# A change to a kernel

A Trainium2 kernel in raw Bass. Each change is traced through the code before it is run; then its result is given, and at the end why.

## The inputs

From the reference program:

~~~python
kernel_name = 'mk_adaln_d1_jaxref_r8_3d26af'
~~~

The reference program's inputs, by name, type and shape:

~~~text
L0_attn_x: float32 [32, 256, 128]
L0_attn_wq: float32 [128, 8, 128]
L0_attn_wk: float32 [128, 8, 128]
L0_attn_wv: float32 [128, 8, 128]
L0_attn_wo: float32 [8, 128, 128]
L0_ffn_Wr: float32 [128, 8]
L0_ffn_br: float32 [8]
L0_ffn_W1: float32 [8, 128, 512]
L0_ffn_b1: float32 [8, 512]
L0_ffn_W2: float32 [8, 512, 128]
L0_ffn_b2: float32 [8, 128]
L0_c: float32 [32, 128]
L0_wmod: float32 [128, 768]
~~~

## The kernel

This version passes the check below. Parts that the changes do not touch are left out, as marked.

~~~python
import math
from contextlib import ExitStack
import numpy as np
import concourse.bass as bass
from concourse import mybir
F32 = mybir.dt.float32
F16 = mybir.dt.float16
BF16 = mybir.dt.bfloat16
I32 = mybir.dt.int32
U32 = mybir.dt.uint32
ALU = mybir.AluOpType
ACT = mybir.ActivationFunctionType
AX = mybir.AxisListType
def adaln_block(nc, x, wq, wk, wv, wo, wr, br, w1, b1, w2, b2, c, wmod, rope_cos, rope_sin, out):
    NB, T, M = x.shape
    H, D = wq.shape[1], wq.shape[2]
    P = 128
    TT = T // P
# ... lines 19 to 21 left out
    WS = 64.0
# ... lines 23 to 25 left out
    K = 2
    F = w1.shape[2]
    FC = F // P
    NTOK = NB * T
    NTT = NB * TT
    TILE = 2 * P
    NTILES = (K * NTOK + E * (TILE - 1)) // TILE
    ENTRIES = NTILES + 1
# ... lines 34 to 39 stand in the diff
        phase = [ctx]
        def sb(name, shape, dt=F32):
            return phase[0].enter_context(nc.sbuf_tensor(name, shape, dt))
        def ps(name, shape, dt=F32):
            return phase[0].enter_context(nc.psum_tensor(name, shape, dt))
        def sem(name):
            return ctx.enter_context(nc.semaphore(name))
        x_all = sb("x_all", [P, NB * TT, M])
        weights = sb("weights", [P, NTT, K])
        token_at = sb("token_at", [P, NTT, K])
# ... lines 50 to 58 left out
        y_rows = nc.dram_tensor("y_rows", [K * NTOK, M], F32).ap()
        mod_dram = nc.dram_tensor("mod_dram", [NB, 2 * M], F32).ap()
        phase[0] = attention = ExitStack()
# ... lines 62 to 69 left out
        mod_t = sb("mod_t", [P, 4, NB])
        mod_rows = sb("mod_rows", [NB, 2 * M])
# ... lines 72 to 74 left out
        guard_a, guard_b = start[0:NB, 0:2 * M], start[0:NB, 2 * M:4 * M]
        c_sb, silu_c, silu_ct = start[0:NB, 4 * M:5 * M], start[0:NB, 5 * M:6 * M], start[:, 6 * M:6 * M + NB]
        b_rows = start[0:E * FC + E, 6 * M + NB:7 * M + NB]
# ... lines 78 to 108 left out
        rows = [sb(f"rows{k}", [P, K, TT, RW]) for k in range(2)]
# ... lines 110 to 121 left out
        top_f = sb("top_f", [P, TT, K])
# ... lines 123 to 127 left out
        one_hot = sb("one_hot", [P, TT * K, E])
# ... lines 129 to 133 left out
        place_k = sb("place_k", [P, TT * K, E])
        place_f = sb("place_f", [P, TT * K])
        place = [sb(f"place{k}", [P, TT * K], I32) for k in range(2)]
# ... lines 137 to 148 left out
        names = """w_in c_in wv_in const_in x_in0 x_in1 ga_in0 ga_in1 consts_ready ones_ready silu_done ct_done
# ... lines 150 to 156 left out
            place_f_done place_ready table_step tail_filled0 tail_filled1 gates_in b_turned b_ready w_ex_in0 w_ex_in1
            ex_hi_done ex_split b_in tile_in0 tile_in1 tile_in2 tile_in3 tile_in4 tile_in5 tile_in6 tile_in7
            places_ready t_done x_hi_done x_split up_done gelu_done hid_hi_done hid_split down_done y_cols_done back_done y_step
            y_stored0 y_stored1 y_stored2 y_stored3 y_stored4 y_stored5 y_stored6 y_stored7 back_in0
            back_in1 back_in2 back_in3 first_done mix_done gated sum_done out_stored0 out_stored1
            out_stored2 out_stored3""".split()
        S = {n: sem(n) for n in names}
        def wait(e, name, value):
            if isinstance(value, int) and value <= 0:
                return
            e.wait_ge(S[name], value)
        counted = {}
        def alone(e, name, value):
            if isinstance(value, int):
                wait(e, name, value)
            else:
                if e not in counted:
                    counted[e] = e.alloc_register("awaited")
                e.reg_mov(counted[e], value)
                e.wait_ge(S["consts_ready"], 1)
                e.wait_ge(S[name], counted[e])
        def iterations(e, body):
            def live(n):
                return [0 <= n + d < NB for d in (2, 1, 0, -1, -2, -3, -4, -5, -6)]
            for n in range(-2, 8):
                body(n // 2, n % 2, live(n))
            with e.Fori(4, NB // 2 - 1) as half:
                for parity in range(2):
                    body(half, parity, [True] * 9)
            for n in range(NB - 2, NB + 6):
                body(n // 2, n % 2, live(n))
# ... lines 188 to 200 left out
        def cap(v, most):
            return min(v, most) if isinstance(v, int) else v
        block = attention.enter_context(nc.Block())
        def fill_tails(e, k):
            e.wait_ge(S["table_step"], 1)
            e.wait_ge(S["filled"], 16 * SPARE)
            for expert in range(k, E, 2):
                end = e.value_load(counts_i[0:1, expert:expert + 1], min_val=0, max_val=NTOK)
                e.dma_start(x_rows[bass.ds(end + expert * REGION, TILE), :].rearrange("(p s) c -> p s c", p=P),
                            filler[:, :, :]).then_inc(S[f"tail_filled{k}"], 16)
            e.wait_ge(S[f"tail_filled{k}"], 16 * E // 2)
        @block.sync
        def _(sp):
            sp.dma_start(c_sb, c).then_inc(S["c_in"], 16)
            sp.dma_start(wmod_sb, wmod).then_inc(S["c_in"], 16)
            sp.dma_start(x_all[:, 0:TT, :], x[0].rearrange("(t p) m -> p t m", p=P)).then_inc(S["x_in0"], 16)
            sp.dma_start(x_all[:, TT:2 * TT, :], x[1].rearrange("(t p) m -> p t m", p=P)).then_inc(S["x_in1"], 16)
# ... lines 218 to 230 left out
            for k in range(2):
                mine = slice(k * E // 2, (k + 1) * E // 2)
# ... lines 233 to 242 left out
            sp.dma_start(mod_dram, mod_rows[:, :]).then_inc(S["mod_stored"], 16)
            sp.wait_ge(S["mod_stored"], 16)
            for parity in range(2):
                sp.dma_start(ga_b[parity][:, :], mod_dram[parity:parity + 1, 0:M].broadcast_to([P, M]))\
                    .then_inc(S[f"ga_in{parity}"], 16)
            xv = x.rearrange("b (t p) m -> p (b t) m", p=P)
            with sp.Fori(1, NB // 2) as half:
                for parity in range(2):
                    sp.wait_ge(S[f"x_in{parity}"], 16 * half)
                    sp.dma_start(x_all[:, bass.ds(half * (2 * TT) + parity * TT, TT), :],
                                 xv[:, bass.ds(half * (2 * TT) + parity * TT, TT), :])\
                        .then_inc(S[f"x_in{parity}"], 16)
            with sp.Fori(1, NB // 2) as half:
                for parity in range(2):
                    row = bass.ds(half * 2 + parity, 1)
                    alone(sp, "x2_done", 4 * half + 2 * parity - 2)
                    sp.wait_ge(S[f"ga_in{parity}"], 16 * half)
                    sp.dma_start(ga_b[parity][:, :], mod_dram[row, 0:M].broadcast_to([P, M]))\
                        .then_inc(S[f"ga_in{parity}"], 16)
            fill_tails(sp, 0)
        @block.gpsimd
        def _(pool):
            pool.memset(ident[:, :], 0.0).then_inc(S["consts_ready"], 1)
            pool.memset(ident_bf[:, :], 0.0).then_inc(S["consts_ready"], 1)
            pool.memset(causal_bf[:, :], 0.0).then_inc(S["consts_ready"], 1)
            pool.wait_ge(S["consts_ready"], 3)
            for tile in (ident, ident_bf):
                pool.affine_select(out=tile[:, :], in_=tile[:, :], compare_op=ALU.not_equal, fill=1.0,
                                   base=0, pattern=[[-1, P]], channel_multiplier=1).then_inc(S["consts_ready"], 1)
            pool.affine_select(out=causal_bf[:, :], in_=causal_bf[:, :], compare_op=ALU.is_ge, fill=MASKED,
# ... lines 273 to 279 stand in the diff
            pool.wait_ge(S["iota_done"], 2)
            pool.affine_select(out=before_bf[:, :], in_=before_bf[:, :], compare_op=ALU.is_ge, fill=1.0,
                               base=0, pattern=[[-1, P]], channel_multiplier=1).then_inc(S["iota_done"], 1)
            pool.memset(filler[:, :, M:RW], SKIP).then_inc(S["iota_done"], 1)
            pool.iota(base_e[:, :], pattern=[[REGION, E]], base=0, channel_multiplier=0,
                      allow_small_or_imprecise_dtypes=True).then_inc(S["iota_done"], 1)
            pool.memset(ones_e[:, :], 1.0).then_inc(S["iota_done"], 1)
            pool.iota(iota_t[:, :], pattern=[[1, ENTRIES]], base=0, channel_multiplier=0,
# ... lines 288 to 302 left out
            def body(half, parity, live):
                n = 2 * half + parity
                _, X, A, B, C, R, N2, RT, ST = live
                other = 1 - parity
                def roots():
                    ssq_in, r = ssq[other], rr[other]
                    wait(pool, "guess_done", 2 * (n + 1))
                    wait(pool, "sq_done", cap(NU * H * n, NU * H * NB))
                    pool.tensor_tensor(out=vx[:, 0:NU * H], in0=ssq_in[:, :], in1=rms_eps[:, :], op=ALU.add)\
                        .then_inc(S["chain_done"], 1)
                    wait(pool, "mv_done", cap(TT * (n + 2), TT * NB))
                    pool.tensor_tensor(out=vx[:, NU * H:NU * H + TT],
                                       in0=mv[other][:, :, 1:2].rearrange("p t o -> p (t o)"), in1=ln_eps[:, :],
                                       op=ALU.add).then_inc(S["chain_done"], 1)
                    wait(pool, "mv2_done", TT * (n - 3))
                    pool.tensor_tensor(out=vx[:, NU * H + TT:NCH],
                                       in0=mv2[parity][:, :, 1:2].rearrange("p t o -> p (t o)"), in1=ln_eps[:, :],
                                       op=ALU.add).then_inc(S["chain_done"], 1)
                    wait(pool, "chain_done", SUMS * (n + 2))
                    pool.tensor_tensor(out=half_vx[:, :], in0=vx[:, :], in1=minus_half[:, :], op=ALU.mult)\
                        .then_inc(S["newton_step"], 1)
                def newton():
                    r = rr[other]
                    wait(pool, "guess_done", 2 * (n + 2))
                    pool.tensor_tensor(out=correction[:, :], in0=guess[:, :], in1=guess[:, :], op=ALU.mult)\
                        .then_inc(S["newton_step"], 1)
                    wait(pool, "newton_step", 4 * (n + 1) + 2)
                    pool.tensor_tensor(out=correction[:, :], in0=correction[:, :], in1=half_vx[:, :], op=ALU.mult)\
                        .then_inc(S["newton_step"], 1)
                    wait(pool, "newton_step", 4 * (n + 1) + 3)
                    pool.tensor_tensor(out=correction[:, :], in0=correction[:, :], in1=three_halves[:, :], op=ALU.add)\
                        .then_inc(S["newton_step"], 1)
                    wait(pool, "newton_step", 4 * (n + 2))
                    wait(pool, "exp_done", cap(2 * H * (n - 2), 2 * H * NB))
                    wait(pool, "xn_ready", cap(TT * n, TT * NB))
                    wait(pool, "xn2_done", TT * (n - 5))
                    pool.tensor_tensor(out=r[:, :], in0=correction[:, :], in1=guess[:, :], op=ALU.mult)\
                        .then_inc(S["rr_done"], 1)
                def add(h):
                    u, heads = h // 2, slice(h % 2 * HH * D, (h % 2 + 1) * HH * D)
                    wait(pool, "rope_done", 2 * NU * n + h + 1)
                    pool.tensor_tensor(out=roped[parity][:, u, heads], in0=roped[parity][:, u, heads],
                                       in1=rope_b[:, u % 2, heads], op=ALU.add).then_inc(S["add_done"], 1)
                def scale_queries(t):
# ... lines 347 to 349 left out
                    r = rr[other][:, t * H:(t + 1) * H].rearrange("p (h o) -> p h o", o=1).to_broadcast([P, H, D])
                    pool.tensor_tensor(out=v, in0=v, in1=r, op=ALU.mult).then_inc(S["qs_done"], 1)
                def gated_residual():
# ... lines 353 to 356 left out
                    pool.tensor_tensor(out=a[:, :, :], in0=a[:, :, :],
                                       in1=ga_b[other][:, :].rearrange("p (o m) -> p o m", o=1)
                                           .to_broadcast([P, TT, M]), op=ALU.mult).then_inc(S["x2_done"], 1)
                    xs = x_all[:, bass.ds(TT * b, TT), :]
                    wait(pool, "x2_done", 2 * b + 1)
                    pool.tensor_tensor(out=xs, in0=xs, in1=a[:, :, :], op=ALU.add).then_inc(S["x2_done"], 1)
                def scatter(t):
                    b = n - 6
                    alone(pool, "place_ready", b + 1)
                    alone(pool, "rows_tagged", b + 1)
                    for j in range(K):
                        at = place[parity][:, t * K + j:t * K + j + 1]
                        pool.indirect_dma_start(
                            out=x_rows, out_offset=bass.IndirectOffsetOnAxis(ap=at, axis=0),
                            in_=rows[parity][:, j, t, :], in_offset=None).then_inc(S[f"scattered{parity}"], 16)
                if A:
                    add(0)
# ... lines 374 to 377 left out
                if A:
                    add(1)
# ... lines 380 to 383 left out
                if ST:
                    b = n - 6
                    wait(pool, "place_e_done", b + 1)
                    pe3 = place_e[:, :, :].rearrange("p t (o e) -> p t o e", o=1).to_broadcast([P, TT, K, E])
                    pool.tensor_tensor(out=place_k[:, :, :].rearrange("p (t j) e -> p t j e", j=K),
                                       in0=one_hot[:, :, :].rearrange("p (t j) e -> p t j e", j=K), in1=pe3,
                                       op=ALU.mult).then_inc(S["place_k_done"], 1)
                if A:
                    add(2)
                if B:
                    scale_queries(1)
                if A:
                    add(3)
                if RT:
                    b = n - 5
                    wait(pool, "route_step", STEPS * b + E_REC)
                    pool.tensor_tensor(out=score[:, :, :], in0=e_lg[:, :, :],
                                       in1=e_rec[:, :].rearrange("p (t o) -> p t o", o=1).to_broadcast([P, TT, E]),
                                       op=ALU.mult).then_inc(S["scored"], 1)
                if ST:
# ... lines 404 to 406 left out
                    w = weights[:, bass.ds(TT * b, TT), :]
                    pool.tensor_tensor(out=w[:, :, 1:2], in0=w[:, :, 0:1],
                                       in1=e_gap[:, :].rearrange("p (t o) -> p t o", o=1), op=ALU.mult)\
                        .then_inc(S["second_weight"], 1)
                if A:
                    add(4)
                if ST:
                    scatter(1)
                if A:
                    add(5)
# ... lines 417 to 428 left out
                if A:
                    add(6)
                if RT:
                    b = n - 5
                    oh = one_hot[:, :, :].rearrange("p (t j) e -> p t j e", j=K)
                    wait(pool, "route_step", STEPS * b + ONE_HOT)
                    wait(pool, "px_done", b)
                    pool.tensor_tensor(out=chosen[:, :, :], in0=oh[:, :, 0, :], in1=oh[:, :, 1, :], op=ALU.add)\
                        .then_inc(S["chose"], 1)
                    wait(pool, "chose", b + 1)
                    pool.tensor_tensor(out=counts[parity][:, :], in0=counts[other][:, :], in1=chosen[:, 0, :],
                                       op=ALU.add).then_inc(S["counted_a"], 1)
                    wait(pool, "counted_a", b + 1)
                    pool.tensor_tensor(out=counts[parity][:, :], in0=counts[parity][:, :], in1=chosen[:, 1, :],
                                       op=ALU.add).then_inc(S["counted"], 1)
                if A:
                    add(7)
                if RT:
                    b = n - 5
                    alone(pool, "rows_copied", b + 1)
                    pool.tensor_copy(rows[other][:, :, :, M:RW].rearrange("p j t o -> p j (t o)"),
                                     token_at[:, bass.ds(TT * b, TT), :].rearrange("p t j -> p j t"))\
                        .then_inc(S["rows_tagged"], 1)
            iterations(pool, body)
            for k in range(2):
                pool.wait_ge(S[f"scattered{k}"], 16 * TT * K * NB // 2)
        @block.scalar
        def _(act):
# ... lines 457 to 459 left out
            for k in range(2):
                nc.scalar.activation(wqk_hi[:, k * HD:(k + 1) * HD], roped[0][:, k, :], ACT.Copy, scale=WS)\
                    .then_inc(S["hi_done"], 1)
            act.wait_ge(S["wvt_done"], 1)
            nc.scalar.activation(roped[1][:, 0, :], UN[0][:, :], ACT.Copy).then_inc(S["wvt_ready"], 1)
            act.wait_ge(S["wvo_done"], 1)
            nc.scalar.activation(roped[1][:, 1, :], UN[1][:, :], ACT.Copy, scale=WS).then_inc(S["wvo_scaled"], 1)
            act.wait_ge(S["wvo_scaled"], 1)
            nc.scalar.activation(wvo_hi[:, :], roped[1][:, 1, :], ACT.Copy).then_inc(S["wvo_hi_done"], 1)
# ... lines 469 to 471 left out
            def body(half, parity, live):
                n = 2 * half + parity
                _, X, A, B, C, R, N2, RT, ST = live
                for h in range(H):
                    if C:
# ... lines 477 to 485 left out
                        nc.scalar.activation(probs[:, h % NPR, 0:T], SC[h % 2][:, 0:T], ACT.Exp,
                                             scale=r[:, kc:kc + 1]).then_inc(S["exp_done"], 1)
                        nc.scalar.activation(probs[:, h % NPR, T:T + P], SC[h % 2][:, T:T + P], ACT.Exp,
                                             scale=r[:, kc + H:kc + H + 1]).then_inc(S["exp_done"], 1)
                    if isinstance(n, int) and n in (0, 1):
                        staged, hi, _ = expert_weights(n, h)
                        wait(act, f"w_ex_in{n}", 32)
                        nc.scalar.activation(hi, staged, ACT.Copy, scale=WS).then_inc(S["ex_hi_done"], 1)
                    if X and h == H_AT:
# ... lines 495 to 497 left out
                        nc.scalar.activation(h_t[:, :], UN[1][:, 0:T], ACT.Identity,
                                             scale=mod_t[:, 1, bass.ds(b, 1)],
                                             bias=mod_t[:, 0, bass.ds(b, 1)]).then_inc(S["ht32_done"], 1)
                    if RT and h == H_AT:
                        b = n - 5
                        wait(act, "h2_back", b + 1)
                        if not isinstance(b, int) or b >= 2:
                            act.wait_ge(S[f"scattered{1 - parity}"], 16 * TT * K * (half + (parity - 7) // 2 + 1))
                        turned = UN[1][:, 4 * P:4 * P + T].rearrange("p (j t m) -> p j t m", j=1, t=TT)
                        nc.scalar.activation(rows[1 - parity][:, :, :, 0:M], turned.to_broadcast([P, K, TT, M]),
                                             ACT.Copy).then_inc(S["rows_copied"], 1)
# ... lines 509 to 544 left out
                    if B and h in VALUES:
# ... lines 546 to 548 left out
                        nc.scalar.activation(vals[1 - parity][:, t, :, 0:D],
                                             UN[1][:, :].rearrange("p (h c) -> p h c", h=H), ACT.Copy,
                                             scale=1.0 / WS).then_inc(S["vals_ready"], 1)
# ... lines 552 to 561 left out
                    if N2 and h == H2_AT:
# ... lines 563 to 566 left out
                        nc.scalar.activation(h2_t[:, :], UN[1][:, 0:T], ACT.Identity,
                                             scale=mod_t[:, 3, bass.ds(b, 1)],
                                             bias=mod_t[:, 2, bass.ds(b, 1)]).then_inc(S["h2t_copied"], 1)
# ... lines 570 to 572 left out
        def _(dve):
            dve.wait_ge(S["ct_done"], 1)
            nc.vector.tensor_copy(silu_ct, OP[0][:, 0:NB]).then_inc(S["ct_ready"], 1)
# ... lines 576 to 580 left out
            nc.vector.tensor_copy(mod_rows[:, :], SC[1][0:NB, 0:2 * M]).then_inc(S["mod_copied"], 1)
            dve.wait_ge(S["mod_copied"], 3)
            nc.vector.tensor_scalar(guard_a, mod_rows[:, :], 0.0, 2.0, ALU.is_ge, ALU.mult).then_inc(S["guard_done"], 1)
            nc.vector.scalar_tensor_tensor(out=guard_b, in0=mod_rows[:, :], scalar=-1.0, in1=mod_rows[:, :],
                                           op0=ALU.mult, op1=ALU.max).then_inc(S["guard_done"], 1)
# ... lines 586 to 588 left out
            nc.vector.scalar_tensor_tensor(out=mod_rows[:, :], in0=guard_b, scalar=0.25, in1=guard_a,
                                           op0=ALU.max, op1=ALU.mult).then_inc(S["guard_done"], 1)
# ... lines 591 to 603 left out
            def body(half, parity, live):
                n = 2 * half + parity
                L, X, A, _, C, R, N2, RT, ST = live
# ... lines 607 to 629 left out
                def route(b, step):
                    at = STEPS * b
                    def after(k):
                        own = alone if step in (TOP_S0, TOP_S1, TOP_I0, TOP_I1) else wait
# ... lines 634 to 672 left out
                def first_weight_den():
                    wait(dve, "gap_exp", n - 5)
                    nc.vector.tensor_scalar(w_den[:, :], e_gap[:, :], 1.0, None, ALU.add).then_inc(S["w_den_done"], 1)
# ... lines 676 to 723 left out
                for h in range(H):
# ... lines 725 to 736 left out
                    if A:
                        wait(dve, "sq_done", HH * (w + 1))
                        wait(dve, "tr_done", NU * (n - 1))
                        nc.vector.tensor_tensor(
# ... lines 741 to 743 left out
                            op=ALU.mult).then_inc(S["ropea_done"], 1)
# ... lines 745 to 751 left out
                    if A:
                        wait(dve, "add_done", w - 3)
                        nc.vector.tensor_tensor(
# ... lines 755 to 758 left out
                            op=ALU.mult).then_inc(S["rope_done"], 1)
# ... lines 760 to 819 left out
            link(nc.vector.tensor_reduce(out=tile_r[:, :], in_=behind, op=ALU.add, axis=AX.X))
            link(nc.vector.tensor_tensor(out=tile_r[:, :], in0=iota_t[:, :], in1=tile_r[:, :], op=ALU.subtract))
            link(nc.vector.tensor_scalar(tile_r[:, :], tile_r[:, :], float(TILE), None, ALU.mult))
            link(nc.vector.scalar_tensor_tensor(out=table[:, 1, :], in0=tile_e[:, :], scalar=float(REGION),
                                                in1=tile_r[:, :], op0=ALU.mult, op1=ALU.add))
            link(nc.vector.tensor_scalar(table[:, 0, :], tile_e[:, :], float(E - 1), None, ALU.min))
            link(nc.vector.tensor_scalar(table[:, 2, :], tile_e[:, :], float(E - 1), float(F), ALU.min, ALU.mult))
        @block.tensor
        def _(pe):
            pe.wait_ge(S["silu_done"], 1)
            pe.wait_ge(S["consts_ready"], 6)
            nc.tensor.transpose(OP[0][:, 0:NB], silu_c, ident[0:NB, 0:NB]).then_inc(S["ct_done"], 1)
            pe.wait_ge(S["ct_ready"], 1)
            for k, j in enumerate((0, 1, 3, 4)):
                nc.tensor.matmul(SC[0][:, k * NB:(k + 1) * NB], wmod_sb[:, j * M:(j + 1) * M], silu_ct,
                                 start=True, stop=True)
            for k, j in enumerate((2, 5)):
                ins = nc.tensor.matmul(SC[1][0:NB, k * M:(k + 1) * M], silu_ct, wmod_sb[:, j * M:(j + 1) * M],
# ... lines 838 to 860 left out
            def body(half, parity, live):
                n = 2 * half + parity
                _, X, A, B, C, _, N2, RT, ST = live
# ... lines 864 to 876 left out
                for h in range(H):
# ... lines 878 to 880 left out
                    if C:
# ... lines 882 to 885 left out
                        mask = causal_bf[:, :].rearrange("p (o c) -> p o c", o=1).to_broadcast([P, TT, P])
# ... lines 887 to 891 left out
                    if A:
# ... lines 893 to 896 left out
                        if isinstance(n, int) and n == 0 and h == 0:
                            wait(pe, "split_done", 2)
                        wait(pe, "rope_done", w - 1)
                        toks = slice(t * P, (t + 1) * P)
# ... lines 901 to 904 left out
                    if (h == 0 and B) or (h == H_AT and X and not B) or (h == H2_AT and N2 and not B):
                        wait(pe, "h2t_copied", cap(n - 4, NB))
                        wait(pe, "ht32_done", cap(n + 1, NB))
# ... lines 908 to 928 left out
                    if B and h in VALUES:
                        b, t = n - 1, VALUES[h]
                        if isinstance(n, int) and n == 1:
# ... lines 932 to 936 left out
                        toks = slice(t * P, (t + 1) * P)
# ... lines 938 to 947 left out
                    if RT and h == H_AT:
# ... lines 949 to 951 left out
                        else:
                            wait(pe, "tr_copied", NU * NB)
# ... lines 954 to 967 left out
                    if RT and h == 1:
                        b = n - 5
                        wait(pe, "h2t_copied", b + 1)
                        wait(pe, "acc_done", cap(TT * (g - 2), TT * H * NB))
# ... lines 972 to 978 left out
                    if ST and h == 2:
                        b = n - 6
                        wait(pe, "counted", b + 1)
                        wait(pe, "acc_done", cap(TT * (g - 2), TT * H * NB))
                        wait(pe, "place_e_done", b)
                        dst = OP[1][:, BESIDE:BESIDE + TT * E]
                        both = counts[parity][:, :].rearrange("p (o e) -> p o e", o=1).to_broadcast([P, TT, E])
# ... lines 986 to 1000 left out
            iterations(pe, body)
            wait(pe, "counted", NB)
            wait(pe, "rows_copied", NB)
            wait(pe, "h2t_copied", NB)
            nc.tensor.matmul(UN[1][:, 0:E], ones_bf[:, :], counts[0][:, :], start=True, stop=True)\
                .then_inc(S["count_done"], 1)
        attention.close()
        phase[0] = late = ExitStack()
# ... lines 1009 to 1014 stand in the diff
        x_lo = [sb(f"x_lo{k}", [P, TILE], F16) for k in range(2)]
        hidden = [sb(f"hidden{k}", [P, FC, TILE]) for k in range(2)]
        hid_hi = [sb(f"hid_hi{k}", [P, FC, TILE], F16) for k in range(2)]
        hid_lo = [sb(f"hid_lo{k}", [P, FC, TILE], F16) for k in range(2)]
# ... lines 1019 to 1029 stand in the diff
            for n in range(1 - SLOTS, NTILES + 2):
                body(n // SLOTS, n % SLOTS, live(n))
        def round_of(turn, slot, d):
            return turn + (slot + d) // SLOTS, (slot + d) % SLOTS
        def entries(e, column):
            registers = [e.alloc_register(f"entry{k}") for k in range(SLOTS)]
            most = (E - 1, E * REGION + (SPARE - 1) * TILE, (E - 1) * F)[column]
            def value(slot):
                return e.snap(registers[slot % SLOTS], min_val=0, max_val=most)
            def fetch(slot, i):
                if not isinstance(i, int) or 0 <= i < NTILES:
                    e.reg_load(registers[slot % SLOTS], table[0:1, column, bass.ds(i, 1)])
            return value, fetch
        block = experts.enter_context(nc.Block())
        @block.sync
        def _(sp):
            first_row, fetch = entries(sp, 1)
            fetch(0, 0)
            def body(turn, slot, live):
                LOAD, _, _, _, _ = live
                if LOAD:
                    i = SLOTS * turn + slot + SLOTS - 1
                    before, at = round_of(turn, slot, SLOTS - 1)
                    alone(sp, "places_ready", i - SLOTS + 1)
# ... lines 1054 to 1062 stand in the diff
                _, _, _, _, BACK = live
                if BACK:
                    i = SLOTS * turn + slot - 2
                    at = (slot - 2) % SLOTS
                    alone(pool, "y_step", 2 * (i + 1))
                    for s in range(TS):
                        pool.indirect_dma_start(
                            out=y_rows, out_offset=bass.IndirectOffsetOnAxis(ap=place_y[at][:, s:s + 1], axis=0),
# ... lines 1071 to 1078 stand in the diff
            fetch(0, 0)
            def body(turn, slot, live):
                n = SLOTS * turn + slot
                _, T1, UPW, _, BACK = live
                parity, other = slot % 2, 1 - slot % 2
                if T1:
                    i = n + 1
                    wait(act, "t_done", i + 1)
                    wait(act, "up_done", FC * (i - 1))
                    nc.scalar.activation(x_hi[other][:, :], XT[0][:, 0:TILE], ACT.Copy).then_inc(S["x_hi_done"], 1)
                if BACK:
                    i = n - 2
                    wait(act, "down_done", i + 1)
                    wait(act, "back_done", i - 1)
                    nc.scalar.activation(y_cols[parity][:, :], DN[parity][:, 0:TILE], ACT.Identity, scale=1.0 / WS,
                                         bias=b_t[:, bass.ds(expert(slot - 2) + E * FC, 1)])\
                        .then_inc(S["y_cols_done"], 1)
                if UPW:
                    mine = expert(slot)
                    def gelu(k):
                        wait(act, "up_done", FC * n + k + 1)
                        wait(act, "hid_split", 2 * (n - 1))
                        nc.scalar.activation(hidden[parity][:, k, :], UP[k // 2][:, (k % 2) * 512:(k % 2) * 512 + TILE],
                                             ACT.Gelu, bias=b_t[:, bass.ds(mine * FC + k, 1)], scale=1.0 / WS)\
                            .then_inc(S["gelu_done"], 1)
                    def high(k):
                        pair = slice(k * FC // 2, (k + 1) * FC // 2)
                        wait(act, "gelu_done", FC * n + (k + 1) * FC // 2)
                        wait(act, "down_done", n - 1)
                        nc.scalar.activation(hid_hi[parity][:, pair, :], hidden[parity][:, pair, :], ACT.Copy)\
                            .then_inc(S["hid_hi_done"], 1)
                    for k in range(FC):
                        gelu(k)
                        if k == FC // 2:
                            high(0)
# ... lines 1114 to 1119 stand in the diff
                n = SLOTS * turn + slot
                _, T1, UPW, _, BACK = live
                parity, other = slot % 2, 1 - slot % 2
                if T1:
                    i = n + 1
                    wait(dve, "x_hi_done", i + 1)
                    wait(dve, "up_done", FC * (i - 1))
                    nc.vector.tensor_tensor(out=x_lo[other][:, :], in0=XT[0][:, 0:TILE], in1=x_hi[other][:, :],
                                            op=ALU.subtract).then_inc(S["x_split"], 1)
                    before, at = round_of(turn, slot, 1)
                    wait(dve, f"y_stored{at}", 16 * TS * before)
                    nc.vector.tensor_copy(place_y[at][:, :], tile_x[at][:, :, M:RW]
                                          .rearrange("p s o -> p (s o)")).then_inc(S["places_ready"], 1)
                if BACK:
                    i = n - 2
                    at = (slot - 2) % SLOTS
                    wait(dve, "back_done", i + 1)
                    nc.vector.tensor_scalar(y_pos[:, :, :].rearrange("p s m -> p (s m)"), YR[:, 0:TILE], 0.0, None,
                                            ALU.max).then_inc(S["y_step"], 1)
                    wait(dve, "y_step", 2 * i + 1)
                    nc.vector.scalar_tensor_tensor(out=y_out[at][:, :, :].rearrange("p s m -> p (s m)"),
                                                   in0=YR[:, 0:TILE], scalar=0.0,
                                                   in1=y_pos[:, :, :].rearrange("p s m -> p (s m)"),
                                                   op0=ALU.min, op1=ALU.add).then_inc(S["y_step"], 1)
                if UPW:
                    for k in range(2):
                        pair = slice(k * FC // 2, (k + 1) * FC // 2)
                        wait(dve, "hid_hi_done", 2 * n + k + 1)
                        wait(dve, "down_done", n - 1)
                        nc.vector.tensor_tensor(out=hid_lo[parity][:, pair, :], in0=hidden[parity][:, pair, :],
# ... lines 1150 to 1155 stand in the diff
            fetch(0, 0)
            def body(turn, slot, live):
                n = SLOTS * turn + slot
                _, T1, UPW, DOWN, BACK = live
                parity, other = slot % 2, 1 - slot % 2
                if T1:
                    i = n + 1
                    before, at = round_of(turn, slot, 1)
                    wait(pe, f"tile_in{at}", 16 * (before + 1))
                    wait(pe, "x_split", i)
                    for s in range(TS):
                        ins = nc.tensor.transpose(XT[0][:, s * P:(s + 1) * P], tile_x[at][:, s, 0:M], ident[:, :])
                    ins.then_inc(S["t_done"], 1)
                if UPW:
                    mine = columns_of(slot)
                    wait(pe, "x_split", n + 1)
                    for k in range(FC):
                        wait(pe, "gelu_done", FC * (n - 1) + k + 1)
                        dst = UP[k // 2][:, (k % 2) * 512:(k % 2) * 512 + TILE]
                        cols = bass.ds(mine + k * P, P)
                        nc.tensor.matmul(dst, w1_hi[:, cols], x_hi[parity][:, :], start=True, stop=False)
                        nc.tensor.matmul(dst, w1_hi[:, cols], x_lo[parity][:, :], start=False, stop=False)
                        nc.tensor.matmul(dst, w1_lo[:, cols], x_hi[parity][:, :], start=False, stop=True)\
                            .then_inc(S["up_done"], 1)
                    fetch(slot + 1, n + 1)
                if BACK:
                    i = n - 2
                    wait(pe, "y_cols_done", i + 1)
                    wait(pe, "y_step", 2 * i)
                    for s in range(TS):
                        ins = nc.tensor.transpose(YR[:, s * M:(s + 1) * M], y_cols[parity][:, s * P:(s + 1) * P],
                                                  ident[:, :])
                    ins.then_inc(S["back_done"], 1)
                if DOWN:
                    i = n - 1
                    mine = columns_of(slot - 1)
                    wait(pe, "y_cols_done", i - 1)
                    wait(pe, "hid_split", 2 * (i + 1))
                    dst = DN[other][:, 0:TILE]
                    for k in range(FC):
                        cols = bass.ds(mine + k * M, M)
                        nc.tensor.matmul(dst, w2_hi[:, cols], hid_hi[other][:, k, :], start=(k == 0), stop=False)
                        nc.tensor.matmul(dst, w2_hi[:, cols], hid_lo[other][:, k, :], start=False, stop=False)
                        ins = nc.tensor.matmul(dst, w2_lo[:, cols], hid_hi[other][:, k, :], start=False,
                                               stop=(k == FC - 1))
# ... lines 1201 to 1291 stand in the diff
def rope_tables(length, width, base=1250.0):
    half = width // 2
    pos = np.arange(length, dtype=np.float32)[:, None]
    freqs = np.power(np.float32(base), -np.arange(half, dtype=np.float32) / np.float32(half)).astype(np.float32)
    rad = (pos * freqs[None, :]).astype(np.float32)
    cos, sin = np.cos(rad).astype(np.float32), np.sin(rad).astype(np.float32)
    return cos, np.concatenate([-sin, sin], axis=1)
# ... lines 1299 to 1312 left out
~~~

## The check

Each version is built for the chip and then run in the instruction-level simulator with its race detector on. The run must end, and the outputs must be finite and agree with the reference within bounds. A version can fail by a data race, a semaphore race, a deadlock, NaN or inf, wrong values, a read of memory that it has not written, or a refusal by the build. The simulator fills memory that was never written with NaN and refuses most reads of bytes that still belong to an earlier tile.

## Change 1, to the kernel above

~~~diff
--- before.py
+++ after.py
@@ -34,6 +34,9 @@
     SPARE = NTILES - K * NTOK // TILE
     REGION = NTOK + TILE
     RW = M + 1
+    GROUP = 2
+    GT = GROUP * TT
+    GROUPS = NB // GROUP
     SKIP = float(1 << 20)
     ctx = ExitStack()
     with ctx:
@@ -273,7 +276,8 @@
                                base=0, pattern=[[1, P]], channel_multiplier=-1).then_inc(S["consts_ready"], 1)
             pool.memset(before_bf[:, :], 0.0).then_inc(S["iota_done"], 1)
             pool.memset(filler[:, :, :], 0.0).then_inc(S["iota_done"], 1)
-            pool.iota(token_at[:, :, :], pattern=[[P, NTT], [NTOK, K]], base=0, channel_multiplier=1,
+            pool.iota(token_at[:, :, :].rearrange("p (n g) j -> p n g j", g=GT),
+                      pattern=[[P * GT * K, GROUPS], [K, GT], [1, K]], base=0, channel_multiplier=GT * K,
                       allow_small_or_imprecise_dtypes=True).then_inc(S["iota_done"], 1)
             pool.iota(iota_e[:, :], pattern=[[1, E]], base=0, channel_multiplier=0,
                       allow_small_or_imprecise_dtypes=True).then_inc(S["iota_done"], 1)
@@ -1009,6 +1013,7 @@
         gb_all = sb("gb_all", [P, NB, M])
         phase[0] = experts = ExitStack()
         SLOTS = 8
+        GATE_STEPS = 8
         tile_x = [sb(f"tile_x{k}", [P, TILE // P, RW]) for k in range(SLOTS)]
         place_y = [sb(f"place_y{k}", [P, TILE // P], I32) for k in range(SLOTS)]
         x_hi = [sb(f"x_hi{k}", [P, TILE], F16) for k in range(2)]
@@ -1019,11 +1024,19 @@
         y_cols = [sb(f"y_cols{k}", [P, TILE]) for k in range(2)]
         y_pos = sb("y_pos", [P, TILE // P, M])
         y_out = [sb(f"y_out{k}", [P, TILE // P, M]) for k in range(SLOTS)]
+        CS = 4
+        back = [sb(f"back{k}", [P, GT, K, M]) for k in range(CS)]
+        gated = [sb(f"gated{k}", [P, GT, M]) for k in range(2)]
+        sums = [sb(f"sums{k}", [P, GT, M]) for k in range(CS)]
         XT = [ps(f"xt{k}", [P, 512]) for k in range(1)]
         UP = [ps(f"up{k}", [P, 1024]) for k in range(2)]
         DN = [ps(f"down{k}", [P, 512]) for k in range(2)]
         YR = ps("y_turned", [P, 512])
         TS = TILE // P
+        first = [UP[0][:, k * 512:k * 512 + GT * M].rearrange("p (g m) -> p g m", g=GT) for k in range(2)]
+        mixed = [UP[1][:, k * 512:k * 512 + GT * M].rearrange("p (g m) -> p g m", g=GT) for k in range(2)]
+        def weight(n, g, k):
+            return weights[:, GT * n + g:GT * n + g + 1, k:k + 1].rearrange("p o k -> p (o k)")
         def tiles(e, body):
             def live(n):
                 return [0 <= n + d < NTILES for d in (SLOTS - 1, 1, 0, -1, -2)]
@@ -1054,9 +1067,17 @@
                     sp.dma_start(tile_x[at][:, :, :], x_rows[bass.ds(first_row(at), TILE), :]
                                  .rearrange("(p s) c -> p s c", p=P)).then_inc(S[f"tile_in{at}"], 16)
                     fetch(at + 1, i + 1)
+                    if SLOTS <= i < SLOTS + GATE_STEPS:
+                        few = slice((i - SLOTS) * NB // GATE_STEPS, (i - SLOTS + 1) * NB // GATE_STEPS)
+                        sp.dma_start(gb_all[:, few, :], mod_dram[few, M:2 * M].rearrange("(o b) m -> o b m", o=1)
+                                     .broadcast_to([P, NB // GATE_STEPS, M])).then_inc(S["gates_in"], 16)
             tiles(sp, body)
-            sp.dma_start(gb_all[:, :, :], mod_dram[:, M:2 * M].rearrange("(o b) m -> o b m", o=1)
-                         .broadcast_to([P, NB, M])).then_inc(S["gates_in"], 16)
+            for k in range(SLOTS):
+                sp.wait_ge(S[f"y_stored{k}"], 16 * TS * ((NTILES - k + SLOTS - 1) // SLOTS))
+            yv = y_rows.rearrange("(n p g j) m -> n p g j m", p=P, g=GT, j=K)
+            for n in range(GROUPS):
+                wait(sp, "sum_done", n - CS + 1)
+                sp.dma_start(back[n % CS][:, :, :, :], yv[n]).then_inc(S[f"back_in{n % CS}"], 16)
         @block.gpsimd
         def _(pool):
             def body(turn, slot, live):
@@ -1071,8 +1092,11 @@
                             in_=y_out[at][:, s, :], in_offset=None, bounds_check=K * NTOK - 1, oob_is_err=False)\
                             .then_inc(S[f"y_stored{at}"], 16)
             tiles(pool, body)
-            for k in range(SLOTS):
-                pool.wait_ge(S[f"y_stored{k}"], 16 * TS * ((NTILES - k + SLOTS - 1) // SLOTS))
+            for n in range(GROUPS):
+                wait(pool, "gated", n + 1)
+                wait(pool, f"out_stored{n % CS}", 16 * (n // CS))
+                pool.tensor_tensor(out=sums[n % CS][:, :, :], in0=gated[n % 2][:, :, :],
+                                   in1=x_all[:, GT * n:GT * (n + 1), :], op=ALU.add).then_inc(S["sum_done"], 1)
         @block.scalar
         def _(act):
             expert, fetch = entries(act, 0)
@@ -1114,6 +1138,24 @@
                             fetch(slot + 1, n + 1)
                     high(1)
             tiles(act, body)
+            ov = out.rearrange("b (t p) m -> p (b t) m", p=P)
+            def store(n):
+                wait(act, "sum_done", n + 1)
+                act.dma_start(ov[:, GT * n:GT * (n + 1), :], sums[n % CS][:, :, :])\
+                    .then_inc(S[f"out_stored{n % CS}"], 16)
+            wait(act, "hid_hi_done", 2 * NTILES)
+            for n in range(GROUPS):
+                act.wait_ge(S[f"back_in{n % CS}"], 16 * (n // CS + 1))
+                wait(act, "mix_done", GT * (n - 1))
+                for g in range(GT):
+                    nc.scalar.activation(first[n % 2][:, g, :], back[n % CS][:, g, 0, :], ACT.Copy,
+                                         scale=weight(n, g, 0)).then_inc(S["first_done"], 1)
+                if n >= 2:
+                    store(n - 2)
+            for n in range(GROUPS - 2, GROUPS):
+                store(n)
+            for k in range(CS):
+                act.wait_ge(S[f"out_stored{k}"], 16 * GROUPS // CS)
         @block.vector
         def _(dve):
             def body(turn, slot, live):
@@ -1150,6 +1192,26 @@
                                                 in1=hid_hi[parity][:, pair, :], op=ALU.subtract)\
                             .then_inc(S["hid_split"], 1)
             tiles(dve, body)
+            dve.wait_ge(S["gates_in"], 16 * GATE_STEPS)
+            def gate(n):
+                wait(dve, "mix_done", GT * (n + 1))
+                wait(dve, "sum_done", n - 1)
+                nc.vector.tensor_tensor(
+                    out=gated[n % 2][:, :, :].rearrange("p (b t) m -> p b t m", b=GROUP),
+                    in0=mixed[n % 2].rearrange("p (b t) m -> p b t m", b=GROUP),
+                    in1=gb_all[:, GROUP * n:GROUP * (n + 1), :].rearrange("p b (o m) -> p b o m", o=1)
+                        .to_broadcast([P, GROUP, TT, M]), op=ALU.mult).then_inc(S["gated"], 1)
+            for n in range(GROUPS):
+                wait(dve, f"back_in{n % CS}", 16 * (n // CS + 1))
+                wait(dve, "gated", n - 1)
+                wait(dve, "first_done", GT * (n + 1))
+                for g in range(GT):
+                    nc.vector.scalar_tensor_tensor(out=mixed[n % 2][:, g, :], in0=back[n % CS][:, g, 1, :],
+                                                   scalar=weight(n, g, 1), in1=first[n % 2][:, g, :],
+                                                   op0=ALU.mult, op1=ALU.add).then_inc(S["mix_done"], 1)
+                if n >= 1:
+                    gate(n - 1)
+            gate(GROUPS - 1)
         @block.tensor
         def _(pe):
             columns_of, fetch = entries(pe, 2)
@@ -1201,91 +1263,6 @@
                     ins.then_inc(S["down_done"], 1)
             tiles(pe, body)
         experts.close()
-        phase[0] = last = ExitStack()
-        GROUP = 2
-        GT = GROUP * TT
-        SLOTS = 4
-        GROUPS = NB // GROUP
-        back = [[sb(f"back{j}{k}", [P, GT, M]) for k in range(SLOTS)] for j in range(K)]
-        first = [sb(f"first{k}", [P, GT, M]) for k in range(2)]
-        mixed = [sb(f"mixed{k}", [P, GT, M]) for k in range(2)]
-        sums = [sb(f"sums{k}", [P, GT, M]) for k in range(SLOTS)]
-        block = last.enter_context(nc.Block())
-        def groups(e, body):
-            for n in range(SLOTS + 1):
-                body(n // SLOTS, n % SLOTS)
-            with e.Fori(1, GROUPS // SLOTS - 1) as turn:
-                for d in range(1, SLOTS + 1):
-                    body(turn + d // SLOTS, d % SLOTS)
-            for n in range(GROUPS - SLOTS + 1, GROUPS):
-                body(n // SLOTS, n % SLOTS)
-        def weight(n, g, k):
-            return weights[:, bass.ds(GT * n + g, 1), k:k + 1].rearrange("p o k -> p (o k)")
-        @block.sync
-        def _(sp):
-            yv = y_rows.rearrange("(j g p) m -> j p g m", j=K, p=P)
-            def body(turn, slot):
-                n = SLOTS * turn + slot
-                alone(sp, "sum_done", n - SLOTS + 1)
-                for j in range(K):
-                    sp.dma_start(back[j][slot][:, :, :], yv[j, :, bass.ds(n * GT, GT), :])\
-                        .then_inc(S[f"back_in{slot}"], 16)
-            groups(sp, body)
-        @block.scalar
-        def _(act):
-            ov = out.rearrange("b (t p) m -> p (b t) m", p=P)
-            def store(turn, slot):
-                n = SLOTS * turn + slot
-                wait(act, "sum_done", n + 1)
-                act.dma_start(ov[:, bass.ds(GT * n, GT), :], sums[slot][:, :, :])\
-                    .then_inc(S[f"out_stored{slot}"], 16)
-            def body(turn, slot):
-                n = SLOTS * turn + slot
-                act.wait_ge(S[f"back_in{slot}"], 16 * K * (turn + 1))
-                wait(act, "mix_done", GT * (n - 1))
-                for g in range(GT):
-                    nc.scalar.activation(first[slot % 2][:, g, :], back[0][slot][:, g, :], ACT.Copy,
-                                         scale=weight(n, g, 0)).then_inc(S["first_done"], 1)
-                if not isinstance(turn, int) or n >= 2:
-                    store(turn + (slot - 2) // SLOTS, (slot - 2) % SLOTS)
-            groups(act, body)
-            for n in range(GROUPS - 2, GROUPS):
-                store(n // SLOTS, n % SLOTS)
-            for k in range(SLOTS):
-                act.wait_ge(S[f"out_stored{k}"], 16 * GROUPS // SLOTS)
-        @block.gpsimd
-        def _(pool):
-            pool.wait_ge(S["gates_in"], 16)
-            def body(turn, slot):
-                n = SLOTS * turn + slot
-                wait(pool, "mix_done", GT * (n + 1))
-                mix = mixed[slot % 2][:, :, :].rearrange("p (b t) m -> p b t m", b=GROUP)
-                pool.tensor_tensor(out=mix, in0=mix, in1=gb_all[:, bass.ds(GROUP * n, GROUP), :]
-                                   .rearrange("p b (o m) -> p b o m", o=1)
-                                   .to_broadcast([P, GROUP, TT, M]), op=ALU.mult).then_inc(S["gated"], 1)
-            groups(pool, body)
-        @block.vector
-        def _(dve):
-            def residual(turn, slot):
-                n = SLOTS * turn + slot
-                wait(dve, "gated", n + 1)
-                wait(dve, f"out_stored{slot}", 16 * turn)
-                nc.vector.tensor_tensor(out=sums[slot][:, :, :], in0=mixed[slot % 2][:, :, :],
-                                        in1=x_all[:, bass.ds(GT * n, GT), :], op=ALU.add).then_inc(S["sum_done"], 1)
-            def body(turn, slot):
-                n = SLOTS * turn + slot
-                dve.wait_ge(S[f"back_in{slot}"], 16 * K * (turn + 1))
-                wait(dve, "sum_done", n - 1)
-                for g in range(GT):
-                    wait(dve, "first_done", GT * n + g + 1)
-                    nc.vector.scalar_tensor_tensor(out=mixed[slot % 2][:, g, :], in0=back[1][slot][:, g, :],
-                                                   scalar=weight(n, g, 1), in1=first[slot % 2][:, g, :],
-                                                   op0=ALU.mult, op1=ALU.add).then_inc(S["mix_done"], 1)
-                if not isinstance(turn, int) or n >= 1:
-                    residual(turn + (slot - 1) // SLOTS, (slot - 1) % SLOTS)
-            groups(dve, body)
-            residual((GROUPS - 1) // SLOTS, (GROUPS - 1) % SLOTS)
-        last.close()
         late.close()
 _INS = ["L0_attn_x", "L0_attn_wq", "L0_attn_wk", "L0_attn_wv", "L0_attn_wo", "L0_ffn_Wr", "L0_ffn_br",
         "L0_ffn_W1", "L0_ffn_b1", "L0_ffn_W2", "L0_ffn_b2", "L0_c", "L0_wmod"]
~~~

### Trace

1. The hunks in order.
 - Constants: GROUP=2, GT=2·TT and GROUPS=NB/2 move to the top.
 - iota: `token_at` gets new row numbers; `iota_done` still counts one for it.
 - Experts phase: GATE_STEPS=8 is added. New SBUF tiles are `back` (4), `gated` (2) and `sums` (4). `first` and `mixed` become views of PSUM tiles UP[0] and UP[1].
 - sync: the `gb_all` load is cut into 8 pieces inside the tile loop. `y_stored` waits move here from gpsimd. `back` loads are one per group.
 - gpsimd: the residual add into `sums`.
 - scalar: `first`, the stores and the final waits.
 - vector: `mixed`, then `gate`.
 - The old last phase is removed, with its own SLOTS=4.

2. Shapes. `chosen[:, 0, :]` and `chosen[:, 1, :]` are the two token tiles added, so TT=2 and GT=4. M stands as a partition count in `y_cols[parity][:, s * P:(s + 1) * P]`, transposed by the full `ident` into M columns, so M=128. GT·M is then 512 fp32, or 2 KiB, one bank.

3. Do the row numbers and the read back agree? Written value: `pattern=[[P * GT * K, GROUPS], [K, GT], [1, K]]` with multiplier GT·K gives 1024n + 8p + 2g + j. The read `"(n p g j) m -> n p g j m"` gives row ((n·128+p)·4+g)·2+j, which is the same. First trip: n=0, p=0 covers rows 0 to 7. Last: p=127, g=3, j=1 of group GROUPS−1 gives 1024·GROUPS−1. K·NTOK = 2·NB·256 = 1024·GROUPS, so the bound `K * NTOK - 1` admits it. Group n, g is token tile 4n+g, the index `weight` and `x_all[:, GT * n:GT * (n + 1), :]` use. The numbers are a permutation, so every row still has one writer. The mapping closes here.

4. Is `i` in `SLOTS <= i < SLOTS + GATE_STEPS` always a Python integer? `tiles` is the unrolled `for n in range(1 - SLOTS, NTILES + 2)`, so yes. i=8 loads batches 0 to NB/8−1, and i=15 loads the last eighth. The old combining loop needed GROUPS divisible by 4, hence NB by 8, which covers the division. `mod_dram` was waited for in attention with `mod_stored`. The DVE waits for all 16·8=128 before reading `gb_all`; only the full total meets that wait, so pieces finishing in any order are harmless.

5. Does anything read `y_rows` before it is written? `sp.wait_ge(S[f"y_stored{k}"], 16 * TS * ((NTILES - k + SLOTS - 1) // SLOTS))` runs on the queue that issues the reads, for all eight slots, and SLOTS is still 8. The Trainium skill's DMA page says only the full completion count of a DMA shows that its data landed; this waits for all of it. The gpsimd wait that was removed is not needed for the add, which follows `gated`, itself behind `back_in`.

6. Reuse of UP. PE's last writes there are counted in `up_done`; ACT waits for each before `gelu`, and `high(1)` waits for `gelu_done` of all FC chunks. `wait(act, "hid_hi_done", 2 * NTILES)` then holds the first write of `first`. Two increments per tile make the number exact. The DVE writes `mixed` in UP[1] only after `first_done`, therefore after those gelu reads. DN and YR, still used by the last BACK stages, are other tiles, so no stale access to UP remains.

7. PSUM banks in the combining loop. UP[0] is two banks, one per parity. Trip n=0: ACT writes bank 0 four times; DVE waits for `first_done` 4 before its first read. n=1: ACT writes bank 1 while DVE reads bank 0. n=2: ACT waits for `mix_done` 4, so all reads of bank 0 are finished. Generally ACT holds until mix n−2 is complete and DVE waits for every write of group n. ACT never touches UP[1] after gelu. Could the two engines meet in one bank? The counts 4(n−1) and 4(n+1) exclude it.

8. Operands. Mix takes `back` from SBUF, a [P,1] SBUF weight and one PSUM input, writing fp32 PSUM. Gate reads one PSUM input and `gb_all`, writing SBUF. The skill's PSUM page allows the Vector engine one PSUM tensor input, and each has one. The gpsimd add has `gated`, `x_all` and `sums`, all SBUF, so its lack of a PSUM port does not matter. All start at partition 0.

9. Buffer reuse and order on DVE. Mix n waits for `gated` n−1, so gate n−2 has read `mixed[n%2]`. Gate n waits for `mix_done` 4(n+1), and `sum_done` n−1, so sum n−2 has read `gated[n%2]`. `back[n%4]`: the load waits for `sum_done` n−3, meaning sum n−4 is done; that implies gate, mix and `first` of n−4. For n=4 the value is 1. `sums[n%4]`: gpsimd waits for 16·(n//4), store n−4. Each of the `back_in` and `out_stored` semaphores therefore has one DMA in flight, and its next increment follows the earlier waits.

10. Can it stall? ACT at trip n does `first(n)` before `store(n - 2)`, which needs sum n−2. That needs gate n−2, issued by DVE after mix n−1, needing first n−1, already issued. Sum n−2 needs store n−6, issued at ACT trip n−4. Load n needs sum n−4, whose gate sits in DVE trip n−3. Last: `gate(GROUPS - 1)`, then sum, then stores of the final two groups, and each slot ends at 16·GROUPS/4. The chain always goes backward, so there is no cycle.

11. Space. New tiles: `back` 4·4096, `gated` 2·2048, `sums` 4·2048, that is 28 KiB per partition beside the expert tiles. PSUM stays XT 1 + UP 4 + DN 2 + YR 1 = 8 banks. The SBUF total needs NB, E and the unprinted tiles of lines 50 to 58, so it cannot be formed; this leaves some doubt about the build.

12. Weighing: no fault appears. The riskiest new access is `first` in UP's banks; `wait(act, "hid_hi_done", 2 * NTILES)` with the `mix_done` and `first_done` counts closes it. What remains is the SBUF total. The forecast is that the version will pass.

Verdict before the run: it passes the check (chance of passing: 87 in 100).

### Result

The version passed the check.

## Why change 1 passed

A near version failed with a data race:

~~~text
PsumBankConflict: PSUM bank conflict (core 0): DVE READ(up0) and the earlier Activation WRITE(up0) both use PSUM bank 1, partitions 0-31, and nothing orders them: the earlier instruction is Activation instruction #2592 and engine DVE is only synchronized with Activation instructions through #2589.
Prior Instruction I-13966 : ACT Activation out=[dt.float32@up0_set+384:[[1024, 128], [1, 128]]] in=[dt.float32@back0_set+768:[[1024, 128], [1, 128]], 0, dt.float32@weights_set+6:[[128, 128], [1, 1]], 0] func=ActivationFunctionType.Copy  update:S[first_done]++1
[cut]
~~~

From that version to this one:

~~~diff
--- before.py
+++ after.py
@@ -1205,6 +1205,6 @@
                 wait(dve, f"back_in{n % CS}", 16 * (n // CS + 1))
                 wait(dve, "gated", n - 1)
+                wait(dve, "first_done", GT * (n + 1))
                 for g in range(GT):
-                    wait(dve, "first_done", GT * n + g + 1)
                     nc.vector.scalar_tensor_tensor(out=mixed[n % 2][:, g, :], in0=back[n % CS][:, g, 1, :],
                                                    scalar=weight(n, g, 1), in1=first[n % 2][:, g, :],
~~~

Moving `first` into PSUM is where this could most easily have broken. `first[n % 2]` is a slice of GT·M = 512 fp32 values, one whole 2 KiB bank, so all four `g` slices share a bank. ScalarE writes it and the Vector engine reads it.

The near version waited inside the loop, `wait(dve, "first_done", GT * n + g + 1)`. That orders each slice by its own bytes, as it did for the SBUF `first` of the earlier kernel, which has no banks.

In its message the prior write goes to `up0_set+384` with scale `weights_set+6`, which is n=0, g=3. DVE is ordered only through #2589 while that write is #2592, three later. So the DVE read is likely the g=0 one, released at `first_done` 1.

This version waits `wait(dve, "first_done", GT * (n + 1))` before the loop: all four writes precede the first read. The other direction is held by `wait(act, "mix_done", GT * (n - 1))`.

The rule is in the message and in the Trainium skill's PSUM page: ScalarE and Vector accesses to one bank and quadrant must be ordered, even at disjoint columns.

On a chip. No chip run of this version is shown, and a pass in the simulator leaves that open.

The trace in hindsight. The forecast was right. Step 7 decided it: one bank per parity, `first_done` 4(n+1) before any DVE read, `mix_done` 4(n−1) before ACT writes again. Step 6 holds too: two `hid_hi_done` increments per tile make `2 * NTILES` exact.

The message agrees with the sizes: weights stride 128 is NTT·K, so NTT=64 and, with TT=2, NB=32; `back0_set` stride 1024 is GT·K·M with GT=4, M=128. The new SBUF recounts to 16384 + 4096 + 8192 bytes, 28 KiB.

Step 11 left the SBUF total open because lines are left out; the pass settles that it fits. The wait for `mod_stored` precedes the gate loads on the same queue, as step 4 says.

To carry over. When a change moves a buffer shared by ScalarE and the Vector engine from SBUF to PSUM, recheck each per-slice wait: the reader needs every write to that bank and quadrant finished that does not itself wait for the read, not only the slice it reads.
